# A change to a kernel

A Trainium2 kernel in Tile for eight cores. Each change is traced through the code before it is run; then its result is given, and at the end why.

## The inputs

From the reference program:

~~~python
kernel_name = 'mk_cond_seq_d2_seqx_r4_d69f15'
~~~

The reference program's inputs, by name, type and shape, before any split over the cores:

~~~text
x: bfloat16 [16, 256, 256]
cond_1024: bfloat16 [16, 256]
condB_cfgscale: bfloat16 [16]
L0_cond_norm_in_w: bfloat16 [256]
L0_cond_pre_w: bfloat16 [256, 256]
L0_cond_harm_w: bfloat16 [256, 16]
L0_cond_harm_b: bfloat16 [256]
L0_cond_style_w: bfloat16 [256, 256]
L0_cond_merge_w: bfloat16 [256, 512]
L0_cond_merge_b: bfloat16 [256]
L0_cond_ffn_w1: bfloat16 [1024, 256]
L0_cond_ffn_b1: bfloat16 [1024]
L0_cond_ffn_w2: bfloat16 [256, 1024]
L0_cond_ffn_b2: bfloat16 [256]
L0_cond_norm_out_w: bfloat16 [256]
L1_cond_W_ada: bfloat16 [256, 256]
L1_cond_b_ada: bfloat16 [256]
L1_cond_ln1_g: bfloat16 [256]
L1_cond_ln1_b: bfloat16 [256]
L1_cond_Wqkv: bfloat16 [3072, 256]
L1_cond_qn_g: bfloat16 [64]
L1_cond_qn_b: bfloat16 [64]
L1_cond_kn_g: bfloat16 [64]
L1_cond_kn_b: bfloat16 [64]
L1_cond_Wout: bfloat16 [256, 1024]
L1_cond_mlp_g: bfloat16 [256]
L1_cond_mlp_b: bfloat16 [256]
L1_cond_Wgate: bfloat16 [8, 256]
L1_cond_fc1s: bfloat16 [8, 1024, 256]
L1_cond_b1s: bfloat16 [8, 1024]
L1_cond_fc2s: bfloat16 [8, 256, 1024]
L1_cond_b2s: bfloat16 [8, 256]
~~~

## The kernel

This version passes the check below.

~~~python
import numpy as np
import ml_dtypes
import concourse.bass as bass
from concourse import mybir
from concourse.libnrt import ArmIdentity, get_fabric
F32 = mybir.dt.float32
F16 = mybir.dt.float16
BF = mybir.dt.bfloat16
AF = mybir.ActivationFunctionType
OP = mybir.AluOpType
AX = mybir.AxisListType
ENG = mybir.EngineType
GROUPS = [list(range(8))]
CORES = ("core_a", "core_b", "hbm")
NPASS = 6
CAP = 96
NPC = 2
LAG = 12
def input_shard_spec():
    return {
        "x": (CORES, None, None),
        "cond_1024": (CORES, None),
        "condB_cfgscale": (CORES,),
        "L1_cond_fc1s": (CORES, None, None),
        "L1_cond_fc2s": (CORES, None, None),
    }
def _bf(a):
    return np.ascontiguousarray(a).astype(ml_dtypes.bfloat16)
def _consts():
    p = np.arange(128)
    ident = np.eye(128, dtype=np.float32)
    cent = np.eye(128, dtype=np.float32) - (p[:, None] // 64 == p[None, :] // 64) / 64.0
    T = 256
    fold = np.zeros((T, T), np.float32)
    for t in range(T):
        for w in range(4):
            fold[min(t + w, T - 1), t] += 0.25
    fold = fold.reshape(2, 128, T).transpose(1, 0, 2).reshape(128, 2 * T)
    ones = np.ones((128, 128), np.float32)
    tri = (p[:, None] <= p[None, :]).astype(np.float32)
    sel = np.zeros((128, 16, 32), np.float32)
    selT = np.zeros((32, 16, 128), np.float32)
    for t in range(16):
        for h in range(2):
            sel[h * 64 : h * 64 + 64, t, 2 * t + h] = 1 / 64.0
            selT[2 * t + h, t, h * 64 : h * 64 + 64] = 1.0
    pos = (np.arange(T) / max(1, T - 1)).astype(np.float32)
    kf = np.arange(1, 9, dtype=np.float32)
    ang = (2.0 * np.pi * pos[:, None] * kf[None, :]).astype(np.float32)
    hst = np.stack([np.sin(ang), np.cos(ang)], -1).reshape(T, 16).astype(np.float32)
    hh = np.zeros((128, T), np.float32)
    hh[:16] = hst.T
    cb1 = np.concatenate([ident, fold, ones, hh], 1)
    iob = np.broadcast_to(np.arange(1, 129, dtype=np.float32), (128, 128))
    cb2 = np.concatenate([cent, tri, sel.reshape(128, -1), iob], 1)
    r = (p % 16).astype(np.float64)
    thr0 = (r / 16)[:, None]
    cps = np.stack([-r * 16.0 ** -(k + 1) - 16.0 ** -(k + 1) + (r * 16.0 ** -(k + 2) if k < NPASS - 1 else 0) for k in range(NPASS)], 1)
    steps = np.broadcast_to(16.0 ** -(np.arange(NPASS) + 1.0), (128, NPASS))
    cf = np.concatenate([ident, thr0, cps, steps], 1).astype(np.float32)
    maskr = ((p % 16)[:, None] == np.arange(16)[None, :]).astype(np.float16)
    return _bf(cb1), _bf(cb2), _bf(selT.reshape(32, -1)), np.ascontiguousarray(cf), np.ascontiguousarray(maskr)
def kernel(tc, ins, outs):
    nc = tc.nc
    out = outs[0]
    PE, ACT, DVE, POOL, SP = nc.tensor, nc.scalar, nc.vector, nc.gpsimd, nc.sync
    cb1_np, cb2_np, st_np, cf_np, mr_np = _consts()
    cb1_d = nc.inline_tensor(cb1_np, name="cb1")
    cb2_d = nc.inline_tensor(cb2_np, name="cb2")
    st_d = nc.inline_tensor(st_np, name="selt")
    cf_d = nc.inline_tensor(cf_np, name="cf")
    mr_d = nc.inline_tensor(mr_np, name="maskr")
    with tc.sbuf_pool(name="keep", bufs=1) as kp:
        def K(shape, dt, name):
            return kp.tile(shape, dt, name=name)
        CB1 = K([128, cb1_np.shape[1]], BF, "CB1")
        CB2 = K([128, cb2_np.shape[1]], BF, "CB2")
        CF = K([128, cf_np.shape[1]], F32, "CF")
        MR = K([128, 16], F16, "MR")
        b2all = K([8, 256], BF, "b2all")
        EXPO = K([128, 3], F32, "EXPO")
        E6, E5, ONE = EXPO[:, 0:1], EXPO[:, 1:2], EXPO[:, 2:3]
        ONEH = K([128, 128], F16, "ONEH")
        VB = K([128, 24], F32, "VB")
        B1S = K([128, 64], F32, "B1S")
        tok = K([128, 4, 264], F32, "tok")
        gm = K([128, 4, 8], F32, "gm")
        GR = K([128, 512], F32, "GR")
        WALL = K([128, 8, 4096], BF, "WALL")
        tokn = K([128, 4, 256], BF, "tokn")
        IDB, ONES, HST = CB1[:, 0:128], CB1[:, 640:768], CB1[0:16, 768:1024]
        FOLD = CB1[:, 128:640].rearrange("p (k t) -> p k t", k=2)
        CENT, TRI = CB2[:, 0:128], CB2[:, 128:256]
        SEL = CB2[:, 256:768].rearrange("p (t m) -> p t m", t=16)
        IOTAB = CB2[:, 768 : 768 + CAP]
        IDF, THR0, CPS, STEP = CF[:, 0:128], CF[:, 128:129], CF[:, 129 : 129 + NPASS], CF[:, 129 + NPASS : 129 + 2 * NPASS]
        B1, B2, BADA, LG, LB, MG, MLB = VB[:, 0:8], VB[:, 8:10], VB[:, 10:12], VB[:, 12:14], VB[:, 14:16], VB[:, 16:18], VB[:, 18:20]
        QG, QB, KG = VB[:, 20:21], VB[:, 21:22], VB[:, 22:23]
        fpool = tc.sbuf_pool(name="fr", bufs=1)
        fp = fpool.__enter__()
        fwork = tc.sbuf_pool(name="fw", bufs=2)
        wk = [fwork.__enter__()]
        front = tc.psum_pool(name="ps", bufs=1)
        ps = front.__enter__()
        share = {
            "w1_n": "a", "aT0": "a", "q0": "a", "aT1": "b", "q1": "b", "La0": "c", "k0": "c", "La1": "d", "k1": "d",
            "Lb0": "e", "vS0": "e", "Lb1": "f", "vS1": "f", "wq_n": "g", "oS0": "g", "wk_n": "h", "oS1": "h", "w1T": "i", "oT0": "i",
            "w2T": "j", "oT1": "j", "wv_n": "k", "woT": "k", "f1_n": "l", "wqT": "l", "f2_n": "m", "wkT": "m", "w2_n": "n", "wvT": "n",
            "pre_n": "o", "hn0": "o", "sty_n": "p", "hn1": "p", "gate": "q", "x11": "q",
        }
        def T(shape, dt, name):
            return fp.tile(shape, dt, name=name, tag=share.get(name, name))
        def W(shape, dt, tag, bufs=None):
            return wk[0].tile(shape, dt, name=tag, tag=tag, bufs=bufs)
        def A(shape=(128, 512), dt=F32):
            return ps.tile(list(shape), dt, name="A", tag="A", bufs=7)
        vpa = T([10, 128], BF, "vpa")
        vpb = T([23, 128], BF, "vpb")
        vpc = T([64, 128], BF, "vpc")
        cfgb = T([128, 2], BF, "cfgb")
        wrow = [T([2, 256], BF, f"wrow{b}") for b in range(2)]
        sE = [T([2, 256], BF, f"sE{b}") for b in range(2)]
        b2row = T([1, 264], BF, "b2row")
        harm = T([128, 2, 16], BF, "harm")
        wg_n = T([8, 256], BF, "wg_n")
        SELTt = T([32, 2048], BF, "SELT")
        SELT = SELTt[:].rearrange("p (t m) -> p t m", t=16)
        xt = T([128, 4, 256], BF, "xt")
        def vec(eng, tile_, row, key, n):
            eng.dma_start(out=tile_[row : row + n, :], in_=ins[key][:].rearrange("(c p) -> c p", p=128))
        def row(eng, dst, key):
            eng.dma_start(out=dst, in_=ins[key][:].rearrange("(o d) -> o d", o=1))
        def load_w(eng, name, key, ot, inn, pat="(t p) i -> p t i"):
            t = T([128, ot, inn], BF, name)
            eng.dma_start(out=t[:], in_=ins[key].rearrange(pat, p=128))
            return t
        SP.dma_start(out=xt[:], in_=ins["x"][:, :, :].rearrange("b (j p) d -> p (b j) d", p=128))
        ACT.dma_start(out=CB1[:], in_=cb1_d[:, :])
        ACT.dma_start(out=harm[:], in_=ins["L0_cond_harm_w"].rearrange("(t p) i -> p t i", p=128))
        SP.dma_start(out=vpa[0:4, :], in_=ins["cond_1024"][:, :].rearrange("b (c p) -> (b c) p", p=128))
        vec(ACT, vpa, 4, "L0_cond_norm_in_w", 2)
        vec(SP, vpa, 6, "L0_cond_harm_b", 2)
        pre_n = load_w(SP, "pre_n", "L0_cond_pre_w", 2, 256)
        sty_n = load_w(SP, "sty_n", "L0_cond_style_w", 2, 256)
        vec(POOL, vpa, 8, "L0_cond_norm_out_w", 2)
        POOL.dma_start(out=cfgb[:], in_=ins["condB_cfgscale"][:].partition_broadcast(128))
        for b in range(2):
            row(POOL, wrow[b][1:2, :], "L0_cond_merge_b")
        vec(POOL, vpb, 0, "L0_cond_ffn_b1", 8)
        vec(POOL, vpb, 8, "L0_cond_ffn_b2", 2)
        row(POOL, b2row[0:1, 0:256], "L0_cond_ffn_b2")
        vec(POOL, vpb, 10, "L1_cond_b_ada", 2)
        vec(POOL, vpb, 12, "L1_cond_ln1_g", 2)
        vec(POOL, vpb, 14, "L1_cond_ln1_b", 2)
        vec(POOL, vpb, 16, "L1_cond_mlp_g", 2)
        vec(POOL, vpb, 18, "L1_cond_mlp_b", 2)
        for i, k in enumerate(("qn_g", "qn_b", "kn_g")):
            for h in range(2):
                row(POOL, vpb[20 + i : 21 + i, h * 64 : h * 64 + 64], "L1_cond_" + k)
        mrg_n = load_w(SP, "mrg_n", "L0_cond_merge_w", 2, 512)
        SP.dma_start(out=wg_n[:], in_=ins["L1_cond_Wgate"][:, :])
        w1_n = load_w(SP, "w1_n", "L0_cond_ffn_w1", 8, 256)
        w2_n = load_w(SP, "w2_n", "L0_cond_ffn_w2", 2, 1024)
        ada_n = load_w(SP, "ada_n", "L1_cond_W_ada", 2, 256)
        SP.dma_start(out=CB2[:], in_=cb2_d[:, :])
        qkv_n = []
        for i, nm in enumerate(("wq_n", "wk_n", "wv_n")):
            t_ = T([128, 8, 256], BF, nm)
            SP.dma_start(out=t_[:], in_=ins["L1_cond_Wqkv"][i * 1024 : (i + 1) * 1024, :].rearrange("(t p) i -> p t i", p=128))
            qkv_n.append(t_)
        SP.dma_start(out=SELTt[:], in_=st_d[:, :])
        out_n = load_w(SP, "out_n", "L1_cond_Wout", 2, 1024)
        SP.dma_start(out=vpc[:], in_=ins["L1_cond_b1s"].rearrange("e (c p) -> (e c) p", p=128))
        SP.dma_start(out=b2all[:], in_=ins["L1_cond_b2s"][:, :])
        SP.dma_start(out=CF[:], in_=cf_d[:, :])
        SP.dma_start(out=MR[:], in_=mr_d[:, :])
        f1_n = load_w(SP, "f1_n", "L1_cond_fc1s", 8, 256, "e (t p) i -> p (e t) i")
        f2_n = load_w(SP, "f2_n", "L1_cond_fc2s", 2, 1024, "e (t p) i -> p (e t) i")
        flip = [0]
        def evac(dst, src, eng=None, scale=None, bias=None):
            if eng is None:
                flip[0] ^= 1
                eng = "v" if flip[0] else "s"
            if eng == "v":
                if scale is None and bias is None:
                    DVE.tensor_copy(dst, src)
                elif bias is None:
                    DVE.tensor_scalar(dst, src, scale, None, OP.mult)
                elif scale is None:
                    DVE.tensor_scalar(dst, src, bias, None, OP.add)
                else:
                    DVE.tensor_scalar(dst, src, scale, bias, OP.mult, OP.add)
            else:
                if scale is None and bias is None:
                    ACT.copy(dst, src)
                else:
                    ACT.activation(dst, src, AF.Identity, bias=0.0 if bias is None else bias, scale=1.0 if scale is None else scale)
        def transpose_rows(dst, src, ot, kc, scale=None, rhs=None, t0=0):
            step = 8 if rhs is None else 4
            for c in range(kc):
                for g in range(0, ot, step):
                    n = min(step, ot - g)
                    pt = A([128, n, 128], BF if rhs is None else F32)
                    for i in range(n):
                        blk = src[:, t0 + g + i, c * 128 : (c + 1) * 128]
                        if rhs is None:
                            PE.transpose(pt[:, i, :], blk, IDB)
                        else:
                            PE.matmul(pt[:, i, :], lhsT=blk, rhs=rhs, start=True, stop=True)
                    evac(dst[:, c, g * 128 : (g + n) * 128], pt[:].rearrange("p n o -> p (n o)"), scale=None if scale is None else scale(c))
                    yield
        def transpose_cols(dst, src, kc):
            for g in range(0, kc, 4):
                n = min(4, kc - g)
                pt = A([128, n, 256], BF)
                for i in range(n):
                    for o in range(2):
                        PE.transpose(pt[:, i, o * 128 : (o + 1) * 128], src[:, o, (g + i) * 128 : (g + i + 1) * 128], IDB)
                evac(dst[:, g : g + n, 0:256], pt[:])
                yield
        def rsqrt(dst, src, eps_, op=OP.add, tmp=None):
            tmp = dst if tmp is None else tmp
            if op == OP.max:
                DVE.tensor_scalar(tmp, src, eps_, None, op)
                ACT.activation(tmp, tmp, AF.Ln)
            else:
                ACT.activation(tmp, src, AF.Ln, bias=(E6 if eps_ == 1e-6 else E5)[0 : tmp.shape[0], :])
            ACT.activation(dst, tmp, AF.Exp, scale=-0.5)
        TABLE = "natural_log_exp_and_others"
        ACT.preload_act_table_set(TABLE)
        POOL.memset(ONEH[:], 1.0)
        DVE.memset(EXPO[:, 0:1], 1e-6)
        DVE.memset(EXPO[:, 1:2], 1e-5)
        DVE.memset(EXPO[:, 2:3], 1.0)
        for b in range(2):
            DVE.memset(sE[b][:], 1.0)
        VA = T([128, 10], F32, "VA")
        COND, NIW, HB, NOW = VA[:, 0:4], VA[:, 4:6], VA[:, 6:8], VA[:, 8:10]
        gate = T([128, 2, 256], F32, "gate")
        preT = T([128, 2, 256], BF, "preT")
        styT = T([128, 2, 256], BF, "styT")
        mrgT = T([128, 4, 256], BF, "mrgT")
        w1T = T([128, 2, 1024], BF, "w1T")
        w2T = T([128, 8, 264], BF, "w2T")
        XR = T([128, 2, 264], BF, "XR")
        WGT = XR[:, :, 256:264]
        condT = T([128, 2, 2], BF, "condT")
        tg = T([128, 2, 2], F32, "tg")
        tgR = T([128, 2, 2, 128], BF, "tgR")
        cfgh = T([128, 2], F32, "cfgh")
        omc = T([128, 2], F32, "omc")
        sh = T([128, 2, 2], F32, "sh")
        wqT = T([128, 2, 1024], BF, "wqT")
        wkT = T([128, 2, 1024], BF, "wkT")
        wvT = T([128, 2, 1024], BF, "wvT")
        woT = T([128, 8, 264], BF, "woT")
        FS = T([128, 4096], BF, "FS")
        def prep_gate():
            pv = A([128, 10], BF)
            PE.transpose(pv[:], vpa[:], IDB[0:10, 0:10])
            DVE.tensor_copy(VA[:], pv[:])
            ph = A([16, 256], BF)
            for o in range(2):
                PE.transpose(ph[:, o * 128 : (o + 1) * 128], harm[:, o, :], IDB)
            hwT = T([16, 256], BF, "hwT")
            DVE.tensor_copy(hwT[:], ph[:])
            nhb = T([128, 2], F32, "nhb")
            DVE.tensor_scalar(nhb[:], HB, -1.0, None, OP.mult)
            pg = A([128, 2, 256], F32)
            for c in range(2):
                PE.matmul(pg[:, c, :], lhsT=hwT[:, c * 128 : (c + 1) * 128], rhs=HST, start=True, stop=True)
            for c in range(2):
                ACT.activation(gate[:, c, :], pg[:, c, :], AF.Exp, bias=nhb[:, c : c + 1], scale=-1.0)
            ACT.activation(gate[:], gate[:], AF.Ln, bias=ONE)
            ACT.activation(gate[:], gate[:], AF.Exp, scale=-1.0)
            yield
            yield from transpose_rows(preT, pre_n, 2, 2, scale=lambda c: NIW[:, c : c + 1])
        def prep_target():
            yield from transpose_rows(styT, sty_n, 2, 2)
            DVE.tensor_copy(condT[:].rearrange("p c b -> p b c"), COND.rearrange("p (b c) -> p b c", b=2))
            ptg = A([128, 2, 2], F32)
            for m in range(2):
                for c in range(2):
                    PE.matmul(ptg[:, m, :], lhsT=styT[:, c, m * 128 : (m + 1) * 128], rhs=condT[:, c, :], start=(c == 0), stop=(c == 1))
            DVE.tensor_copy(tg[:], ptg[:])
            tsqb = T([128, 2, 2], BF, "tsqb")
            DVE.tensor_tensor(tsqb[:], tg[:], tg[:], OP.mult)
            pts = A([128, 2], F32)
            for c in range(2):
                PE.matmul(pts[:], lhsT=ONES, rhs=tsqb[:, c, :], start=(c == 0), stop=(c == 1))
            rnt = T([128, 2], F32, "rnt")
            rsqrt(rnt[:], pts[:], 1e-24, OP.max, rnt[:])
            DVE.tensor_scalar(cfgh[:], cfgb[:], 2.0, -2.0, OP.min, OP.max)
            DVE.tensor_scalar(cfgh[:], cfgh[:], 0.5, None, OP.mult)
            DVE.tensor_scalar(omc[:], cfgh[:], -1.0, 1.0, OP.mult, OP.add)
            DVE.scalar_tensor_tensor(rnt[:], rnt[:], -1.0, cfgh[:], OP.mult, OP.mult)
            for b in range(2):
                tgs = W([128, 2], F32, "tgs")
                DVE.tensor_scalar(tgs[:], tg[:, :, b], rnt[:, b : b + 1], None, OP.mult)
                for c in range(2):
                    DVE.tensor_scalar(tgR[:, c, b, :], ONES, tgs[:, c : c + 1], None, OP.mult)
            yield
        def prep_merge():
            yield from transpose_cols(mrgT, mrg_n, 4)
            tgb = T([128, 2, 2], BF, "tgb")
            DVE.tensor_copy(tgb[:], tg[:])
            for b in range(2):
                pr = A([1, 256], F32)
                for c in range(2):
                    PE.matmul(pr[:], lhsT=tgb[:, c, b : b + 1], rhs=mrgT[:, 2 + c, :], start=(c == 0), stop=(c == 1))
                DVE.tensor_copy(wrow[b][0:1, :], pr[:])
            yield
        def prep_ffn():
            yield from transpose_rows(w1T, w1_n, 8, 2, scale=lambda c: NOW[:, c : c + 1])
            pvb = A([128, 23], BF)
            PE.transpose(pvb[:], vpb[:], IDB[0:23, 0:23])
            DVE.tensor_copy(VB[:, 0:23], pvb[:])
            POOL.memset(XR[:], 0.0)
            pw = A([128, 2, 8], BF)
            for c in range(2):
                PE.transpose(pw[:, c, :], wg_n[:, c * 128 : (c + 1) * 128], IDB[0:8, 0:8])
            for c in range(2):
                POOL.tensor_copy(XR[:, c, c * 128 : (c + 1) * 128], IDB)
            DVE.tensor_copy(XR[:, :, 256:264], pw[:])
            yield
        def prep_ffn2():
            yield from transpose_cols(w2T, w2_n, 8)
            pwg = A([128, 8, 8], F32)
            for k in range(8):
                for c in range(2):
                    PE.matmul(pwg[:, k, :], lhsT=w2_n[:, c, k * 128 : (k + 1) * 128], rhs=WGT[:, c, :], start=(c == 0), stop=(c == 1))
            DVE.tensor_copy(w2T[:, :, 256:264], pwg[:])
            b2c = T([128, 2], BF, "b2c")
            DVE.tensor_copy(b2c[:], B2)
            pb2 = A([1, 8], F32)
            for c in range(2):
                PE.matmul(pb2[:], lhsT=b2c[:, c : c + 1], rhs=WGT[:, c, :], start=(c == 0), stop=(c == 1))
            DVE.tensor_copy(b2row[0:1, 256:264], pb2[:])
            yield
        def prep_shift():
            sg = T([128, 2, 2], F32, "sg")
            ACT.activation(sg[:], condT[:], AF.Exp, scale=-1.0)
            DVE.tensor_scalar(sg[:], sg[:], 1.0, None, OP.add)
            DVE.reciprocal(sg[:], sg[:])
            sil = T([128, 2, 2], BF, "sil")
            DVE.tensor_tensor(sil[:], sg[:], condT[:], OP.mult)
            adaT = T([128, 2, 256], BF, "adaT")
            yield from transpose_rows(adaT, ada_n, 2, 2)
            psh = A([128, 2, 2], F32)
            for m in range(2):
                for c in range(2):
                    PE.matmul(psh[:, m, :], lhsT=adaT[:, c, m * 128 : (m + 1) * 128], rhs=sil[:, c, :], start=(c == 0), stop=(c == 1))
            lbb = T([128, 2], F32, "lbb")
            DVE.tensor_tensor(lbb[:], LB, BADA, OP.add)
            for m in range(2):
                DVE.tensor_scalar(sh[:, m, :], psh[:, m, :], lbb[:, m : m + 1], None, OP.add)
            yield
        def prep_qkv():
            yield from transpose_rows(wqT, qkv_n[0], 8, 2, rhs=CENT)
            yield from transpose_rows(wkT, qkv_n[1], 8, 2, rhs=CENT)
            yield from transpose_rows(wvT, qkv_n[2], 8, 2)
        def prep_out():
            yield from transpose_cols(woT, out_n, 8)
            pwo = A([128, 8, 8], F32)
            for k in range(8):
                for c in range(2):
                    PE.matmul(pwo[:, k, :], lhsT=out_n[:, c, k * 128 : (k + 1) * 128], rhs=WGT[:, c, :], start=(c == 0), stop=(c == 1))
            DVE.tensor_copy(woT[:, :, 256:264], pwo[:])
            pvc = A([128, 64], BF)
            PE.transpose(pvc[:], vpc[:], IDB[0:64, 0:64])
            DVE.tensor_copy(B1S[:], pvc[:])
            yield
        def prep_expert():
            yield from transpose_rows(FS[:, 0:2048].rearrange("p (c h) -> p c h", c=2), f1_n, 8, 2)
            yield from transpose_cols(FS[:, 2048:4096].rearrange("p (k d) -> p k d", k=8), f2_n, 8)
            with tc.collective(replica_groups=GROUPS, shared_outs=[WALL[:]], sems=1) as cc:
                i0 = cc.remote_dma_broadcast_einops(WALL[:], FS[:], remote_sem=cc.sems[0], repeat="R p f -> S p R f")
                cc.wait_inc(cc.sems[0], i0, acquire=[WALL[:]])
            yield
        def chain(b):
            ssq, rx = (T([128, 2], F32, f"{n}{b}") for n in ("ssq", "rx"))
            La = T([128, 4, 2, 256], BF, f"La{b}")
            xn, fT, gT, gsq = (La[:, i] for i in range(4))
            for j in range(2):
                jk = W([128, 256], BF, "jk")
                ACT.activation(jk[:], xt[:, 2 * b + j, :], AF.Square, scale=1.0 / 16, accum_out=ssq[:, j : j + 1])
            rsqrt(rx[:], ssq[:], 1e-6)
            for j in range(2):
                DVE.tensor_scalar(xn[:, j, :], xt[:, 2 * b + j, :], rx[:, j : j + 1], None, OP.mult)
            xT = T([128, 2, 256], BF, f"xT{b}")
            px = A([128, 2, 256], BF)
            for c in range(2):
                for j in range(2):
                    PE.transpose(px[:, c, j * 128 : (j + 1) * 128], xt[:, 2 * b + j, c * 128 : (c + 1) * 128], IDB)
            evac(xT[:], px[:], "v")
            yield 1
            pf = A([128, 2, 256])
            for c in range(2):
                for k in range(2):
                    PE.matmul(pf[:, c, :], lhsT=xn[:, k, c * 128 : (c + 1) * 128], rhs=FOLD[:, k, :], start=(k == 0), stop=(k == 1))
            evac(fT, pf[:], "s")
            yield 1
            if b == 0:
                yield from prep_gate()
            pz = A([128, 2, 256])
            for m in range(2):
                for c in range(2):
                    PE.matmul(pz[:, m, :], lhsT=preT[:, c, m * 128 : (m + 1) * 128], rhs=fT[:, c, :], start=(c == 0), stop=(c == 1))
            DVE.tensor_tensor(gT, pz[:], gate[:], OP.mult)
            DVE.tensor_tensor(gsq, gT, gT, OP.mult)
            yield 1
            if b == 0:
                yield from prep_target()
            pd = A([128, 2, 256])
            for c in range(2):
                PE.matmul(pd[:, 0, :], lhsT=tgR[:, c, b, :], rhs=gT[:, c, :], start=(c == 0), stop=(c == 1))
            for c in range(2):
                PE.matmul(pd[:, 1, :], lhsT=ONES, rhs=gsq[:, c, :], start=(c == 0), stop=(c == 1))
            rg = W([128, 256], F32, "rg")
            rsqrt(rg[:], pd[:, 1, :], 1e-24, OP.max, rg[:])
            sc = W([128, 256], F32, "sc")
            DVE.tensor_tensor(sc[:], pd[:, 0, :], rg[:], OP.mult)
            oms = W([128, 256], BF, "oms")
            DVE.tensor_scalar(oms[:], sc[:], omc[:, b : b + 1], None, OP.add)
            DVE.tensor_scalar(sE[b][0:1, :], sc[0:1, :], -1.0, cfgh[0:1, b : b + 1], OP.mult, OP.add)
            Lb = T([128, 4, 2, 256], BF, f"Lb{b}")
            u, y, ysq, hT0 = (Lb[:, i] for i in range(4))
            DVE.tensor_tensor(u, gT, oms[:].rearrange("p (o t) -> p o t", o=1).broadcast_to([128, 2, 256]), OP.mult)
            yield 1
            if b == 0:
                yield from prep_merge()
            py = A([128, 2, 256])
            for m in range(2):
                for c in range(4):
                    PE.matmul(py[:, m, :], lhsT=mrgT[:, c, m * 128 : (m + 1) * 128], rhs=xT[:, c, :] if c < 2 else u[:, c - 2, :], start=(c == 0), stop=False)
                PE.matmul(py[:, m, :], lhsT=wrow[b][:, m * 128 : (m + 1) * 128], rhs=sE[b][:], start=False, stop=True)
            DVE.tensor_copy(y, py[:])
            ACT.activation(ysq, py[:], AF.Square, scale=1.0 / 16)
            pys = A([128, 256])
            for m in range(2):
                PE.matmul(pys[:], lhsT=ONES, rhs=ysq[:, m, :], start=(m == 0), stop=(m == 1))
            ry = W([128, 256], BF, "ry")
            ryf = W([128, 256], F32, "rg")
            rsqrt(ry[:], pys[:], 1e-6, tmp=ryf[:])
            DVE.tensor_tensor(hT0, y, ry[:].rearrange("p (o t) -> p o t", o=1).broadcast_to([128, 2, 256]), OP.mult)
            yield 1
            if b == 0:
                yield from prep_ffn()
            aT = T([128, 8, 256], BF, f"aT{b}")
            for mp in range(4):
                pa = A([128, 2, 256])
                for i in range(2):
                    m = mp * 2 + i
                    for c in range(2):
                        PE.matmul(pa[:, i, :], lhsT=w1T[:, c, m * 128 : (m + 1) * 128], rhs=hT0[:, c, :], start=(c == 0), stop=(c == 1))
                for i in range(2):
                    m = mp * 2 + i
                    ACT.activation(aT[:, m, :], pa[:, i, :], AF.Gelu, bias=B1[:, m : m + 1])
                if b == 1 and mp == 3:
                    ACT.preload_act_table_set(TABLE)
                yield 1
            if b == 0:
                yield from prep_expert()
                yield from prep_ffn2()
                yield from prep_shift()
            x1 = T([128, 2, 264], F32, f"x1{b}")
            st = T([128, 2, 6], F32, f"st{b}")
            mv = T([128, 2, 2], F32, f"mv{b}")
            r1 = T([128, 2], F32, f"r1{b}")
            hn = T([128, 2, 256], BF, f"hn{b}")
            for n in range(2):
                pn = A([128, 264], F32)
                for k in range(8):
                    PE.matmul(pn[:], lhsT=aT[:, k, n * 128 : (n + 1) * 128], rhs=w2T[:, k, :], start=(k == 0), stop=False)
                PE.matmul(pn[:], lhsT=ONES[0:1, :], rhs=b2row[:], start=False, stop=False)
                for c in range(2):
                    PE.matmul(pn[:], lhsT=xT[:, c, n * 128 : (n + 1) * 128], rhs=XR[:, c, :], start=False, stop=(c == 1))
                evac(x1[:, n, :], pn[:], "s")
                DVE.bn_stats(st[:, n, :], x1[:, n, 0:256])
                DVE.bn_aggr(mv[:, n, :], st[:, n, :])
                yield 1
            rsqrt(r1[:], mv[:, :, 1], 1e-5)
            for n in range(2):
                DVE.tensor_scalar(hn[:, n, :], x1[:, n, 0:256], mv[:, n, 0:1], r1[:, n : n + 1], OP.subtract, OP.mult)
            hT = T([128, 2, 256], BF, f"hT{b}")
            phn = A([128, 2, 256], BF)
            for c in range(2):
                for n in range(2):
                    PE.transpose(phn[:, c, n * 128 : (n + 1) * 128], hn[:, n, c * 128 : (c + 1) * 128], IDB)
            for c in range(2):
                evac(hT[:, c, :], phn[:, c, :], "v", scale=LG[:, c : c + 1], bias=sh[:, c, b : b + 1])
            yield 1
            if b == 0:
                yield from prep_qkv()
            qh = T([128, 8, 256], BF, f"q{b}")
            kh = T([128, 8, 256], BF, f"k{b}")
            def qk(tp):
                return (qh if tp < 4 else kh)[:, 2 * (tp % 4) : 2 * (tp % 4) + 2, :]
            pvar = ps.tile([32, 256], F32, name="V", tag="V", bufs=1)
            sqs = []
            def variance(tp):
                for i in range(2):
                    PE.matmul(pvar[:], lhsT=SEL[:, 2 * tp + i, :], rhs=sqs[tp][:, i, :], start=(tp == 0 and i == 0), stop=(tp == 7 and i == 1))
            for tp in range(8):
                wt = wqT if tp < 4 else wkT
                pq = A([128, 2, 256])
                for i in range(2):
                    m = (tp % 4) * 2 + i
                    for c in range(2):
                        PE.matmul(pq[:, i, :], lhsT=wt[:, c, m * 128 : (m + 1) * 128], rhs=hT[:, c, :], start=(c == 0), stop=(c == 1))
                evac(qk(tp), pq[:], "s")
                sq = W([128, 2, 256], BF, "sq", 3)
                DVE.tensor_tensor(sq[:], qk(tp), qk(tp), OP.mult)
                sqs.append(sq)
                if tp:
                    variance(tp - 1)
                yield 1
            variance(7)
            rB = T([32, 256], BF, f"rB{b}")
            rBf = W([32, 256], F32, "rBf", 1)
            rsqrt(rB[:], pvar[:], 1e-5, tmp=rBf[:])
            vS = T([128, 2, 16, 66], BF, f"vS{b}")
            POOL.memset(vS[:, :, :, 64:66], 1.0)
            for n in range(2):
                for hf in range(2):
                    pvv = A([128, 8, 64], F32)
                    for c in range(2):
                        PE.matmul(pvv[:].rearrange("p h d -> p (h d)"), lhsT=hT[:, c, n * 128 : (n + 1) * 128], rhs=wvT[:, c, hf * 512 : (hf + 1) * 512], start=(c == 0), stop=(c == 1))
                    evac(vS[:, n, hf * 8 : (hf + 1) * 8, 0:64], pvv[:])
                    yield 1
            oS = T([128, 2, 1024], BF, f"oS{b}")
            def scale_pair(tp):
                pb = A([128, 2, 256])
                for i in range(2):
                    PE.matmul(pb[:, i, :], lhsT=SELT[:, 2 * tp + i, :], rhs=rB[:], start=True, stop=True)
                v_ = qk(tp)
                DVE.scalar_tensor_tensor(v_, pb[:], QG if tp < 4 else KG, v_, OP.mult, OP.mult)
                if tp < 4:
                    DVE.tensor_scalar(v_, v_, QB, None, OP.add)
            Ps = {}
            def attend(t):
                s = [A([128, 2, 256]) for _ in range(2)]
                for mt in range(2):
                    for hh in range(2):
                        PE.matmul(
                            s[hh][:, mt, :],
                            lhsT=kh[hh * 64 : hh * 64 + 64, t, mt * 128 : (mt + 1) * 128],
                            rhs=qh[hh * 64 : hh * 64 + 64, t, :],
                            start=True, stop=True,
                        )
                P = W([128, 2, 2, 256], BF, "P", 3)
                for hh in range(2):
                    ACT.activation(P[:, hh], s[hh][:], AF.Exp, scale=0.125)
                Ps[t] = P
            def weigh(t):
                P = Ps[t]
                po = A([128, 2, 2, 66], F32)
                for nt in range(2):
                    for hh in range(2):
                        for mt in range(2):
                            PE.matmul(
                                po[:, nt, hh, :],
                                lhsT=P[:, hh, mt, nt * 128 : (nt + 1) * 128],
                                rhs=vS[:, mt, 2 * t + hh, :],
                                start=(mt == 0), stop=(mt == 1),
                            )
                rz = W([128, 2, 2, 1], F32, "rz", 3)
                DVE.reciprocal(rz[:], po[:, :, :, 64:65])
                for nt in range(2):
                    DVE.tensor_tensor(
                        oS[:, nt, t * 128 : (t + 1) * 128].rearrange("p (h d) -> p h d", h=2),
                        po[:, nt, :, 0:64], rz[:, nt, :, :].broadcast_to([128, 2, 64]), OP.mult)
            scale_pair(0)
            scale_pair(4)
            yield 1
            for t in range(8):
                attend(t)
                if t % 2 == 0 and t < 6:
                    scale_pair(t // 2 + 1)
                    scale_pair(t // 2 + 5)
                yield 1
                if t:
                    weigh(t - 1)
                    yield 1
            weigh(7)
            yield 1
            if b == 0:
                yield from prep_out()
            oT = T([128, 8, 256], BF, f"oT{b}")
            for t in range(0, 8, 4):
                pt = A([128, 4, 256], BF)
                for i in range(4):
                    for n in range(2):
                        PE.transpose(pt[:, i, n * 128 : (n + 1) * 128], oS[:, n, (t + i) * 128 : (t + i + 1) * 128], IDB)
                evac(oT[:, t : t + 4, :], pt[:])
                yield 1
            for n in range(2):
                pw_ = A([128, 264], F32)
                for t in range(8):
                    PE.matmul(pw_[:], lhsT=oT[:, t, n * 128 : (n + 1) * 128], rhs=woT[:, t, :], start=(t == 0), stop=(t == 7))
                DVE.tensor_tensor(tok[:, 2 * b + n, :], pw_[:], x1[:, n, :], OP.add)
                yield 1
            B = slice(2 * b, 2 * b + 2)
            L = tok[:, B, 256:264]
            mx = T([128, 2, 1], F32, f"mx{b}")
            DVE.tensor_reduce(mx[:], L, AX.X, OP.max)
            ge = T([128, 2, 8], F32, f"ge{b}")
            DVE.tensor_tensor(ge[:], L, mx[:].broadcast_to([128, 2, 8]), OP.subtract)
            ACT.activation(ge[:], ge[:], AF.Exp)
            gs = T([128, 2, 1], F32, f"gs{b}")
            DVE.tensor_reduce(gs[:], ge[:], AX.X, OP.add)
            DVE.reciprocal(gs[:], gs[:])
            DVE.tensor_tensor(gm[:, B, :], ge[:], gs[:].broadcast_to([128, 2, 8]), OP.mult)
            grep = T([128, 2, 8, 16], F32, f"grep{b}")
            pgr = A([128, 2, 128], F32)
            for n in range(2):
                DVE.tensor_copy(grep[:, n], gm[:, 2 * b + n, :].rearrange("p (e o) -> p e o", o=1).broadcast_to([128, 8, 16]))
                PE.transpose(pgr[:, n, :], grep[:, n].rearrange("p e r -> p (e r)"), IDF)
            DVE.tensor_copy(GR[:, b * 256 : (b + 1) * 256], pgr[:].rearrange("p n t -> p (n t)"))
            for n in range(2):
                DVE.bn_stats(st[:, n, :], tok[:, 2 * b + n, 0:256])
                DVE.bn_aggr(mv[:, n, :], st[:, n, :])
            rsqrt(r1[:], mv[:, :, 1], 1e-5)
            for n in range(2):
                DVE.tensor_scalar(tokn[:, 2 * b + n, :], tok[:, 2 * b + n, 0:256], mv[:, n, 0:1], r1[:, n : n + 1], OP.subtract, OP.mult)
            yield 1
        order = tc.manual_schedule(engines={ENG.PE, ENG.Activation, ENG.DVE})
        order.__enter__()
        c0, c1 = chain(0), chain(1)
        ahead = behind = 0
        live0 = live1 = True
        while live0 or live1:
            if live0:
                u = next(c0, "end")
                live0 = u != "end"
                ahead += u == 1
            if (ahead >= (1 if behind < 9 else LAG) or not live0) and live1:
                live1 = next(c1, "end") != "end"
                ahead -= 1
                behind += 1
        order.__exit__(None, None, None)
        front.__exit__(None, None, None)
        fwork.__exit__(None, None, None)
        fpool.__exit__(None, None, None)
        with (
            tc.sbuf_pool(name="bk", bufs=1, reuse_waits="tile") as bp,
            tc.sbuf_pool(name="bw", bufs=2, reuse_waits="tile") as bw,
            tc.psum_pool(name="pt", bufs=1, reuse_waits="tile") as pq2,
        ):
            wk[0] = bw
            def Q(shape, dt=F32):
                return pq2.tile(list(shape), dt, name="Q", tag="Q", bufs=3)
            def T(shape, dt, name):
                return bp.tile(shape, dt, name=name)
            V16 = T([128, 512], F32, "V16")
            THR = T([128, 8], F32, "THR")
            every = T([128, 8, 4, 256], BF, "every")
            wal = [WALL[:, e] for e in range(8)]
            with tc.collective(replica_groups=GROUPS, shared_outs=[V16[:], THR[:], every[:]], sems=2 + NPC) as cc:
                i0 = cc.remote_dma_broadcast_einops(V16[:], GR[:], remote_sem=cc.sems[0], rearrange="R (S c) f -> S (R c) f", sizes={"c": 16})
                cc.wait_inc(cc.sems[0], i0, acquire=[V16[:]])
                base = T([128, NPASS + 1], F32, "base")
                part = T([128, NPASS + 1], F32, "part")
                thr = T([128, 1], F32, "thr")
                DVE.tensor_copy(base[:, 0:1], THR0)
                DVE.memset(part[:, 0:1], 0.0)
                for k in range(NPASS):
                    jk = W([128, 512], BF, "jv")
                    cnt = W([128, 1], F32, "cnt")
                    DVE.scalar_tensor_tensor(jk[:], V16[:], part[:, k : k + 1], base[:, k : k + 1].broadcast_to([128, 512]), OP.subtract, OP.is_ge, accum_out=cnt[:])
                    cm = W([128, 16], F16, "cm")
                    DVE.tensor_scalar(cm[:], MR[:], cnt[:], None, OP.mult)
                    pc = Q([128, 16])
                    PE.matmul(pc[:], lhsT=ONEH[:], rhs=cm[:], start=True, stop=True)
                    jn = W([128, 16], F32, "jn")
                    DVE.scalar_tensor_tensor(base[:, k + 1 : k + 2], base[:, k : k + 1], part[:, k : k + 1], CPS[:, k : k + 1], OP.add, OP.add)
                    DVE.scalar_tensor_tensor(jn[:], pc[:], 512.0, STEP[:, k : k + 1].broadcast_to([128, 16]), OP.is_ge, OP.mult, accum_out=part[:, k + 1 : k + 2])
                DVE.tensor_tensor(thr[:], base[:, NPASS : NPASS + 1], part[:, NPASS : NPASS + 1], OP.add)
                i1 = cc.remote_dma_broadcast_einops(THR[:], thr[:], remote_sem=cc.sems[1], repeat="R p f -> S p (R f)")
                cc.wait_inc(cc.sems[1], i1, acquire=[THR[:]])
                mskf = T([128, 4, 8], F32, "mskf")
                mskb = T([128, 4, 8], BF, "mskb")
                thb = THR[:].rearrange("p (o e) -> p o e", o=1).broadcast_to([128, 4, 8])
                DVE.tensor_tensor(mskb[:], gm[:], thb, OP.is_ge)
                DVE.tensor_tensor(mskf[:], gm[:], thb, OP.is_ge)
                ppos = Q([128, 4, 8])
                PE.matmul(ppos[:], lhsT=TRI, rhs=mskb[:], start=True, stop=False)
                for n in range(1, 4):
                    PE.matmul(ppos[:, n:4], lhsT=ONES, rhs=mskb[:, 0 : 4 - n], start=False, stop=(n == 3))
                pos = T([128, 4, 8], F32, "pos")
                DVE.tensor_tensor(pos[:], ppos[:], mskf[:], OP.mult)
                gmm = T([128, 4, 8], BF, "gmm")
                POOL.tensor_tensor(gmm[:], gm[:], mskf[:], OP.mult)
                acc = [pq2.tile([128, 2, 256], F32, name=f"acc{i}", tag=f"acc{i}", bufs=1) for i in range(2)]
                xsT, hg, STs = {}, {}, {}
                def stage_a(e):
                    S = W([128, 4, CAP], BF, "S1", 2)
                    Sw = W([128, 4, CAP], BF, "Sw", 2)
                    for n in range(4):
                        DVE.tensor_scalar(S[:, n, :], IOTAB, pos[:, n, e : e + 1], None, OP.is_equal)
                    for n in range(4):
                        DVE.tensor_scalar(Sw[:, n, :], IOTAB, pos[:, n, e : e + 1], gm[:, n, e : e + 1], OP.is_equal, OP.mult)
                    px_ = Q([128, 2, CAP])
                    for c in range(2):
                        for n in range(4):
                            PE.matmul(px_[:, c, :], lhsT=tokn[:, n, c * 128 : (c + 1) * 128], rhs=S[:, n, :], start=(n == 0), stop=(n == 3))
                    xs = W([128, 2, CAP], BF, "xs", 2)
                    for c in range(2):
                        DVE.tensor_scalar(xs[:, c, :], px_[:, c, :], MG[:, c : c + 1], MLB[:, c : c + 1], OP.mult, OP.add)
                    xsT[e] = xs
                    pst = Q([CAP, 4, 128], BF)
                    for n in range(4):
                        PE.transpose(pst[:, n, :], Sw[:, n, :], IDB)
                    ST = W([CAP, 512], BF, "ST", 3)
                    ACT.copy(ST[:], pst[:].rearrange("p n t -> p (n t)"))
                    STs[e] = ST
                def stage_b(e):
                    g = W([128, 8, CAP], BF, "hg", 2)
                    for hf in range(2):
                        ph_ = pq2.tile([128, 4, CAP], F32, name="H", tag="H", bufs=3)
                        for i in range(4):
                            m = hf * 4 + i
                            for c in range(2):
                                PE.matmul(ph_[:, i, :], lhsT=wal[e][:, c * 1024 + m * 128 : c * 1024 + (m + 1) * 128], rhs=xsT[e][:, c, :], start=(c == 0), stop=(c == 1))
                        hb = W([128, 4, CAP], F32, "hb", 2)
                        DVE.tensor_tensor(hb[:], ph_[:], B1S[:, e * 8 + hf * 4 : e * 8 + hf * 4 + 4].rearrange("p (m o) -> p m o", o=1).broadcast_to([128, 4, CAP]), OP.add)
                        ACT.activation(g[:, hf * 4 : hf * 4 + 4, :], hb[:], AF.Gelu_apprx_tanh)
                    hg[e] = g
                def stage_c(e):
                    py_ = Q([CAP, 256])
                    for k in range(8):
                        PE.matmul(py_[:], lhsT=hg[e][:, k, :], rhs=wal[e][:, 2048 + k * 256 : 2048 + (k + 1) * 256], start=(k == 0), stop=(k == 7))
                    Y = W([CAP, 256], BF, "Y", 2)
                    evac(Y[:], py_[:], "v" if e % 2 else "s")
                    for n in range(4):
                        PE.matmul(acc[n // 2][:, n % 2, :], lhsT=STs[e][:, n * 128 : (n + 1) * 128], rhs=Y[:], start=False, stop=(e == 7 and n % 2 == 1))
                stage_a(0)
                stage_a(1)
                pgm = Q([8, 4, 128], BF)
                for n in range(4):
                    PE.transpose(pgm[:, n, :], gmm[:, n, :], IDB)
                gmT = T([8, 4, 128], BF, "gmT")
                ACT.copy(gmT[:], pgm[:])
                for n in range(4):
                    PE.matmul(acc[n // 2][:, n % 2, :], lhsT=gmT[:, n, :], rhs=b2all[:], start=(n % 2 == 0), stop=False)
                for e in range(8):
                    stage_b(e)
                    if e + 2 < 8:
                        stage_a(e + 2)
                    stage_c(e)
                FO = T([128, 4, 256], BF, "FO")
                for n in range(4):
                    DVE.tensor_tensor(FO[:, n, :], acc[n // 2][:, n % 2, :], tok[:, n, 0:256], OP.add)
                per = 4 // NPC
                ov = out[:, :, :].flatten_outer_dims().rearrange("(r j p) d -> p r j d", r=8, p=128)
                place = {}
                for q in range(512):
                    a_ = ArmIdentity(q, n=512)
                    place[(a_.node_id_4, a_.logical)] = a_.pa
                fab = get_fabric()
                for arm in tc.SwitchCoreId([ENG.Pool, ENG.SP, ENG.Activation]):
                    me = arm.logical % 8
                    root = place[(arm.node_id_4, arm.logical - me)]
                    mask = fab.get_dma_mask(arm.pa.rid, int(arm.pa.se_id), root.rid, int(root.se_id))
                    if me:
                        for q in range(NPC):
                            cc.remote_dma(every[:, me, q * per : (q + 1) * per, :], FO[:, q * per : (q + 1) * per, :], remote_sem=cc.sems[2 + q], pid=root.pnc, routing_id=root.rid, dma_engine_mask=mask)
                    else:
                        total = 0
                        for r in range(1, 8):
                            o = place[(arm.node_id_4, arm.logical + r)]
                            total += fab.get_dma_mask(o.rid, int(o.se_id), root.rid, int(root.se_id)).bit_count()
                        SP.dma_start(out=ov[:, 0], in_=FO[:])
                        for q in range(NPC):
                            cc.wait_inc(cc.sems[2 + q], total, acquire=[every[:, :, q * per : (q + 1) * per, :]])
                            for h, eng in ((0, SP), (1, ACT)):
                                lo, hi = (1, 4) if h == 0 else (4, 8)
                                for j in range(q * per, (q + 1) * per):
                                    eng.dma_start(out=ov[:, lo:hi, j], in_=every[:, lo:hi, j])
~~~

## The check

Each version is built for the chip and then run in the instruction-level simulator with its race detector on. The run must end, and the outputs must be finite and agree with the reference within bounds. A version can fail by a data race, a semaphore race, a deadlock, NaN or inf, wrong values, a read of memory that it has not written, or a refusal by the build. The simulator fills memory that was never written with NaN and refuses most reads of bytes that still belong to an earlier tile. Tile gives a tile its slot at its first write; tiles of one tag take their slots in the order in which the code first writes them, while other ready work may be reordered; a deadlock over slots is found when the kernel is built. The race detector takes semaphore waits and drains, with what follows from them, as order. Queue order serves between TensorE's matmuls and transposes, except in the row-tile case below; on another engine it does not order a compute instruction's write after an earlier compute instruction's read, whatever the distance. It also counts as data races, when nothing orders them, two engines on one PSUM bank and 32-partition quadrant, reads included; two matmuls from different row tiles of one tiling mode into one bank and quadrant; and two Pool instructions in which different Q7 cores both read or both write the same 16 partitions, the cores being counted from each operand's start partition. A wait on an engine's compute instruction covers its earlier compute instructions. Most reads of SBUF or PSUM bytes last written under another tensor's name are refused, padding included.

## Change 1, to the kernel above

~~~diff
--- before.py
+++ after.py
@@ -16,6 +16,7 @@
 CAP = 96
 NPC = 2
 LAG = 12
+RATE = 1
 def input_shard_spec():
     return {
         "x": (CORES, None, None),
@@ -95,7 +96,7 @@
         IOTAB = CB2[:, 768 : 768 + CAP]
         IDF, THR0, CPS, STEP = CF[:, 0:128], CF[:, 128:129], CF[:, 129 : 129 + NPASS], CF[:, 129 + NPASS : 129 + 2 * NPASS]
         B1, B2, BADA, LG, LB, MG, MLB = VB[:, 0:8], VB[:, 8:10], VB[:, 10:12], VB[:, 12:14], VB[:, 14:16], VB[:, 16:18], VB[:, 18:20]
-        QG, QB, KG = VB[:, 20:21], VB[:, 21:22], VB[:, 22:23]
+        QB = VB[:, 20:21]
         fpool = tc.sbuf_pool(name="fr", bufs=1)
         fp = fpool.__enter__()
         fwork = tc.sbuf_pool(name="fw", bufs=2)
@@ -115,7 +116,7 @@
         def A(shape=(128, 512), dt=F32):
             return ps.tile(list(shape), dt, name="A", tag="A", bufs=7)
         vpa = T([10, 128], BF, "vpa")
-        vpb = T([23, 128], BF, "vpb")
+        vpb = T([21, 128], BF, "vpb")
         vpc = T([64, 128], BF, "vpc")
         cfgb = T([128, 2], BF, "cfgb")
         wrow = [T([2, 256], BF, f"wrow{b}") for b in range(2)]
@@ -124,6 +125,7 @@
         harm = T([128, 2, 16], BF, "harm")
         wg_n = T([8, 256], BF, "wg_n")
         SELTt = T([32, 2048], BF, "SELT")
+        gains = T([32, 2, 64], BF, "gains")
         SELT = SELTt[:].rearrange("p (t m) -> p t m", t=16)
         xt = T([128, 4, 256], BF, "xt")
         def vec(eng, tile_, row, key, n):
@@ -154,9 +156,11 @@
         vec(POOL, vpb, 14, "L1_cond_ln1_b", 2)
         vec(POOL, vpb, 16, "L1_cond_mlp_g", 2)
         vec(POOL, vpb, 18, "L1_cond_mlp_b", 2)
-        for i, k in enumerate(("qn_g", "qn_b", "kn_g")):
+        for i, k in enumerate(("qn_b",)):
             for h in range(2):
                 row(POOL, vpb[20 + i : 21 + i, h * 64 : h * 64 + 64], "L1_cond_" + k)
+        for i, k in enumerate(("qn_g", "kn_g")):
+            POOL.dma_start(out=gains[:, i, :], in_=ins["L1_cond_" + k][:].partition_broadcast(32))
         mrg_n = load_w(SP, "mrg_n", "L0_cond_merge_w", 2, 512)
         SP.dma_start(out=wg_n[:], in_=ins["L1_cond_Wgate"][:, :])
         w1_n = load_w(SP, "w1_n", "L0_cond_ffn_w1", 8, 256)
@@ -300,8 +304,7 @@
                 for c in range(2):
                     DVE.tensor_scalar(tgR[:, c, b, :], ONES, tgs[:, c : c + 1], None, OP.mult)
             yield
-        def prep_merge():
-            yield from transpose_cols(mrgT, mrg_n, 4)
+        def prep_row():
             tgb = T([128, 2, 2], BF, "tgb")
             DVE.tensor_copy(tgb[:], tg[:])
             for b in range(2):
@@ -311,10 +314,9 @@
                 DVE.tensor_copy(wrow[b][0:1, :], pr[:])
             yield
         def prep_ffn():
-            yield from transpose_rows(w1T, w1_n, 8, 2, scale=lambda c: NOW[:, c : c + 1])
-            pvb = A([128, 23], BF)
-            PE.transpose(pvb[:], vpb[:], IDB[0:23, 0:23])
-            DVE.tensor_copy(VB[:, 0:23], pvb[:])
+            pvb = A([128, 21], BF)
+            PE.transpose(pvb[:], vpb[:], IDB[0:21, 0:21])
+            DVE.tensor_copy(VB[:, 0:21], pvb[:])
             POOL.memset(XR[:], 0.0)
             pw = A([128, 2, 8], BF)
             for c in range(2):
@@ -359,6 +361,11 @@
             yield from transpose_rows(wqT, qkv_n[0], 8, 2, rhs=CENT)
             yield from transpose_rows(wkT, qkv_n[1], 8, 2, rhs=CENT)
             yield from transpose_rows(wvT, qkv_n[2], 8, 2)
+        def prep_gains():
+            for i in range(2):
+                v_ = SELTt[:, i * 1024 : (i + 1) * 1024].rearrange("p (a d) -> p a d", d=64)
+                DVE.tensor_tensor(v_, v_, gains[:, i : i + 1, :].broadcast_to([32, 16, 64]), OP.mult)
+            yield
         def prep_out():
             yield from transpose_cols(woT, out_n, 8)
             pwo = A([128, 8, 8], F32)
@@ -377,6 +384,30 @@
                 i0 = cc.remote_dma_broadcast_einops(WALL[:], FS[:], remote_sem=cc.sems[0], repeat="R p f -> S p R f")
                 cc.wait_inc(cc.sems[0], i0, acquire=[WALL[:]])
             yield
+        def background():
+            yield from transpose_cols(mrgT, mrg_n, 4)
+            yield "merge"
+            yield from transpose_rows(w1T, w1_n, 8, 2, scale=lambda c: NOW[:, c : c + 1])
+            yield from prep_ffn()
+            yield "ffn"
+            yield from prep_ffn2()
+            yield from prep_shift()
+            yield "ffn2"
+            yield from prep_qkv()
+            yield from prep_gains()
+            yield "qkv"
+            yield from prep_out()
+            yield "out"
+            yield from prep_expert()
+            yield "expert"
+        bg = background()
+        done = set()
+        def fill(n):
+            for _ in range(n):
+                done.add(next(bg, "end"))
+        def need(name):
+            while name not in done:
+                fill(1)
         def chain(b):
             ssq, rx = (T([128, 2], F32, f"{n}{b}") for n in ("ssq", "rx"))
             La = T([128, 4, 2, 256], BF, f"La{b}")
@@ -428,7 +459,8 @@
             DVE.tensor_tensor(u, gT, oms[:].rearrange("p (o t) -> p o t", o=1).broadcast_to([128, 2, 256]), OP.mult)
             yield 1
             if b == 0:
-                yield from prep_merge()
+                need("merge")
+                yield from prep_row()
             py = A([128, 2, 256])
             for m in range(2):
                 for c in range(4):
@@ -444,8 +476,7 @@
             rsqrt(ry[:], pys[:], 1e-6, tmp=ryf[:])
             DVE.tensor_tensor(hT0, y, ry[:].rearrange("p (o t) -> p o t", o=1).broadcast_to([128, 2, 256]), OP.mult)
             yield 1
-            if b == 0:
-                yield from prep_ffn()
+            need("ffn")
             aT = T([128, 8, 256], BF, f"aT{b}")
             for mp in range(4):
                 pa = A([128, 2, 256])
@@ -459,10 +490,7 @@
                 if b == 1 and mp == 3:
                     ACT.preload_act_table_set(TABLE)
                 yield 1
-            if b == 0:
-                yield from prep_expert()
-                yield from prep_ffn2()
-                yield from prep_shift()
+            need("ffn2")
             x1 = T([128, 2, 264], F32, f"x1{b}")
             st = T([128, 2, 6], F32, f"st{b}")
             mv = T([128, 2, 2], F32, f"mv{b}")
@@ -490,8 +518,7 @@
             for c in range(2):
                 evac(hT[:, c, :], phn[:, c, :], "v", scale=LG[:, c : c + 1], bias=sh[:, c, b : b + 1])
             yield 1
-            if b == 0:
-                yield from prep_qkv()
+            need("qkv")
             qh = T([128, 8, 256], BF, f"q{b}")
             kh = T([128, 8, 256], BF, f"k{b}")
             def qk(tp):
@@ -534,7 +561,7 @@
                 for i in range(2):
                     PE.matmul(pb[:, i, :], lhsT=SELT[:, 2 * tp + i, :], rhs=rB[:], start=True, stop=True)
                 v_ = qk(tp)
-                DVE.scalar_tensor_tensor(v_, pb[:], QG if tp < 4 else KG, v_, OP.mult, OP.mult)
+                DVE.tensor_tensor(v_, pb[:], v_, OP.mult)
                 if tp < 4:
                     DVE.tensor_scalar(v_, v_, QB, None, OP.add)
             Ps = {}
@@ -584,8 +611,7 @@
                     yield 1
             weigh(7)
             yield 1
-            if b == 0:
-                yield from prep_out()
+            need("out")
             oT = T([128, 8, 256], BF, f"oT{b}")
             for t in range(0, 8, 4):
                 pt = A([128, 4, 256], BF)
@@ -634,10 +660,13 @@
                 u = next(c0, "end")
                 live0 = u != "end"
                 ahead += u == 1
+                fill(RATE)
             if (ahead >= (1 if behind < 9 else LAG) or not live0) and live1:
                 live1 = next(c1, "end") != "end"
                 ahead -= 1
                 behind += 1
+                fill(RATE)
+        need("expert")
         order.__exit__(None, None, None)
         front.__exit__(None, None, None)
         fwork.__exit__(None, None, None)
~~~

### Trace

1. Hunks in order.
- `RATE = 1` is a new constant.
- `QG, QB, KG` becomes `QB = VB[:, 20:21]`, and `vpb` shrinks from 23 rows to 21.
- New tile `gains` [32, 2, 64] BF in `fp`, with its own tag.
- Vector loads: only `qn_b` goes to `vpb` row 20; `qn_g` and `kn_g` go to `gains` by two POOL DMAs.
- `prep_merge` becomes `prep_row` and loses the `mrgT` transposes. `prep_ffn` loses the `w1T` transposes and uses 21 rows.
- `prep_gains` multiplies `SELTt` in place on DVE.
- `background()` chains mrgT, w1T, ffn, ffn2, shift, qkv, gains, out, expert; `fill` and `need` advance it.
- `chain` replaces most of the `if b == 0: yield from prep_...` blocks by `need(...)`. `prep_expert` moves from before `prep_ffn2` to the end.
- `scale_pair` multiplies by `pb` only.
- The driver loop calls `fill(RATE)` after each chain step and `need("expert")` at the end.
- The `share` table has no hunk.

2. Does the gain folding keep the values? SELT column index is t*128 + h*64 + d. Columns 0 to 1023 hold t = 0..7, which `scale_pair` uses for tp 0..3 through `2 * tp + i`, so they are the q tiles. The view `"p (a d) -> p a d"` with d=64 is [32, 16, 64], and `gains[:, i : i + 1, :]` broadcasts to it. i=0 is `qn_g` over q; i=1 is `kn_g` over k. Each selector entry 1.0 becomes gain[d], so `pb` = r * gain, and `DVE.tensor_tensor(v_, pb[:], v_, OP.mult)` gives what the three-factor product gave, up to bf16 rounding of a gain already loaded as bf16. It has one PSUM input and one SBUF input, which the Trainium skill's PSUM page allows on VectorE. The `need("qkv")` trace places the multiplication ahead of every `scale_pair`. Values agree.

3. Are the 21 rows written before the transpose? Rows 0..7, 8..9, 10..11, up to 18..19 come from `vec`, and row 20 from two `row` calls of 64 columns. That is 21 rows, read as `vpb[:]` with `IDB[0:21, 0:21]`. `VB[:, 0:21]` covers every remaining slice, the last being `QB`. Closed by the count.

4. Now the driver loop, by hand.
- Trip 1: `next(c0)` runs to the yield after `xT`; u = 1, `ahead` = 1. `fill(1)` runs `transpose_cols(mrgT, mrg_n, 4)`, one group of four, and yields. Since `behind` is 0, `ahead >= 1` holds, so `next(c1)` runs, then `fill(1)` yields `"merge"`.
- Trip 2: `next(c0)` issues `pf` and `fT`. `fill(1)` enters `transpose_rows(w1T, w1_n, 8, 2, scale=lambda c: NOW[:, c : c + 1])` for c = 0 and traces its evacuation with `NOW[:, 0:1]`, that is `VA[:, 8:9]`.
- Trip 3: only here does `next(c0)` enter `prep_gate`, whose `DVE.tensor_copy(VA[:], pv[:])` is the first write of `VA`.

5. What covers that read of `VA`? The old code ran the w1T transposes in `prep_ffn`, long after `prep_gate`. The new trace has the reader one trip earlier than the writer, and no other line writes `VA`. It is therefore a read of bytes not yet written. A dependency tracked from trace order would make the later copy wait for the read, not the reverse. This is a real fault, but the memory content becomes visible in the simulator, if the build gets that far.

6. Shared slots with the moved blocks. `fp` has `bufs=1`, so a tag with two tiles has one slot, and the second tile's first write needs every accessor of the first to be done.
- "a": `w1_n`, then `aT0`. The w1T transposes precede `need("ffn")`'s return, and `aT0` follows. Closes.
- "n": `w2_n`, then `wvT`. `prep_ffn2` reads `w2_n` before `prep_qkv`. Closes.
- "k": `wv_n`, then `woT`. `prep_qkv` before `prep_out`. Closes.
- "g", "h": `wq_n` and `wk_n` are read in `prep_qkv`; `oS0` and `oS1` come after `need("qkv")`. Closes.
- "l" and "m": `"f1_n": "l", "wqT": "l"` and `"f2_n": "m", "wkT": "m"`. These need the expert block's place.

7. Tag "l" followed through. `f1_n` takes the slot by its load, `load_w(SP, "f1_n", ...)`. Its only readers are the transposes in `prep_expert`: `transpose_rows(FS[:, 0:2048]..., f1_n, 8, 2)`. In the old trace those ran at chain 0's expert step, before `prep_qkv`. In `background()` the order is `yield from prep_qkv()`, then `prep_gains`, `prep_out`, and only then `prep_expert`. So the first evacuation into `wqT` waits for the release of `f1_n`, which waits for PE transposes traced later.

8. Could those transposes go first? `order = tc.manual_schedule(engines={ENG.PE, ENG.Activation, ENG.DVE})` fixes the order on PE, ACT and DVE. `transpose_rows(wqT, ..., rhs=CENT)` uses step 4, so it produces four groups, each one `A` tile; its evacuations sit on DVE and ACT. Blocked there, the `A` tiles, `bufs=7`, never empty. Further on, PE must run chain 0's `pq` matmuls with `lhsT=wt[:, c, ...]` from `wqT`, or stall on an `A` slot, ahead of the `f1_n` transposes. Even where a `fill` runs qkv early, `prep_expert` stays behind it in the same generator.

9. The cycle: write of `wqT` needs release of `f1_n`; release needs the `prep_expert` transposes on PE; those stand in PE order behind work that needs the evacuations of `wqT`. `wkT` against `f2_n` repeats it on tag "m". No slot count or engine choice opens it, because `fp` gives one slot per tag. The cycle holds on every schedule.

10. Remaining places, briefly. The collective in `prep_expert` still runs before the front pools close, because `need("expert")` precedes `order.__exit__`. `XR` is memset on POOL and partly rewritten with the same neighbours as before. `gains` adds 256 bytes per partition.

11. Ranking. Two faults stand: the early read of `VA`, and the slot cycle on "l" and "m". The cycle is found when the kernel is built, before any byte is read in the simulator, and is certain. The early `VA` read would be the failure only if it were refused ahead of slot allocation, which no printed line shows. Forecast: the build finds a deadlock over the slot of `f1_n` and `wqT`.

Verdict before the run: it deadlocks (chance of passing: 2 in 100).

### Result

The version deadlocked.

~~~text
concourse.bass_interp.DeadlockException: Deadlock detected!
Tile vS0_879 (needed by I-880, InstMemset from kernel.py::550) is waiting for a slot of tag 'e' of pool 'fr' (bufs=1); all of that tag's slots are held by Lb0_460.
Tile wqT_208 (needed by I-483, InstTensorCopy from kernel.py::199) is waiting for a slot of tag 'l' of pool 'fr' (bufs=1); all of that tag's slots are held by f1_n_183.
Tile vS1_1134 (needed by I-1135, InstMemset from kernel.py::550) is waiting for a slot of tag 'f' of pool 'fr' (bufs=1); all of that tag's slots are held by Lb1_476.
If the tiles on a line above must be live at the same time, raise bufs= for their tag or give some of them another tag.
Core 0, ins I-511, InstTensorCopy from kernel.py::469 deadlocked waiting for instruction I-499, InstTensorCopy from kernel.py::190 to start in instruction I-511
Core 0, ins I-512, InstActivation from kernel.py::470 deadlocked waiting for instruction I-511, InstTensorCopy from kernel.py::469 to complete in instruction I-512
Core 0, ins I-512, InstActivation from kernel.py::470 deadlocked waiting for instruction I-483, InstTensorCopy from kernel.py::199 to start in instruction I-512
Core 0, ins I-514, InstMatmult from kernel.py::473 deadlocked waiting for instruction I-512, InstActivation from kernel.py::470 to complete in instruction I-514
Core 0, ins I-515, InstMatmult from kernel.py::473 deadlocked waiting for instruction I-512, InstActivation from kernel.py::470 to complete in instruction I-515
Core 0, ins I-515, InstMatmult from kernel.py::473 deadlocked waiting for instruction I-514, InstMatmult from kernel.py::473 to start in instruction I-515
Core 0, ins I-518, InstActivation from kernel.py::231 deadlocked waiting for instruction I-515, InstMatmult from kernel.py::473 to complete in instruction I-518
Core 0, ins I-518, InstActivation from kernel.py::231 deadlocked waiting for instruction I-512, InstActivation from kernel.py::470 to start in instruction I-518
[cut]
~~~

## Trying a fix

Step 9 found this: wqT_208, needed by I-483, waits for tag 'l', held by f1_n_183. Putting prep_expert before prep_qkv frees 'l' and 'm' without more SBUF. Step 5's early VA read is mended too, with its twin: prep_shift reads condT at fill 10, trip 7; prep_target writes it in trip 9.

~~~diff
--- before.py
+++ after.py
@@ -261,7 +261,4 @@
         FS = T([128, 4096], BF, "FS")
         def prep_gate():
-            pv = A([128, 10], BF)
-            PE.transpose(pv[:], vpa[:], IDB[0:10, 0:10])
-            DVE.tensor_copy(VA[:], pv[:])
             ph = A([16, 256], BF)
             for o in range(2):
@@ -282,5 +279,4 @@
         def prep_target():
             yield from transpose_rows(styT, sty_n, 2, 2)
-            DVE.tensor_copy(condT[:].rearrange("p c b -> p b c"), COND.rearrange("p (b c) -> p b c", b=2))
             ptg = A([128, 2, 2], F32)
             for m in range(2):
@@ -386,4 +382,8 @@
             yield
         def background():
+            pv = A([128, 10], BF)
+            PE.transpose(pv[:], vpa[:], IDB[0:10, 0:10])
+            DVE.tensor_copy(VA[:], pv[:])
+            DVE.tensor_copy(condT[:].rearrange("p c b -> p b c"), COND.rearrange("p (b c) -> p b c", b=2))
             yield from transpose_cols(mrgT, mrg_n, 4)
             yield "merge"
@@ -394,4 +394,6 @@
             yield from prep_shift()
             yield "ffn2"
+            yield from prep_expert()
+            yield "expert"
             yield from prep_qkv()
             yield from prep_gains()
@@ -399,6 +401,4 @@
             yield from prep_out()
             yield "out"
-            yield from prep_expert()
-            yield "expert"
         bg = background()
         done = set()
~~~

The readers of f1_n and f2_n now stand before the writes of wqT and wkT in trace order. VA and condT are written in fill 1, before fills 3 and 10 and before prep_gate. The other shared tags keep their first tile's readers ahead of the next tile's write, and no tile is added, so no space is. The remaining risk is a hidden fault in the gain loads or the broadcast, which this build never reached in simulation. Chance of passing: 86 in 100.

The patched version passed the check.

The pass confirms that no slot cycle is left and that the values agree; it was not run on a chip. The patch cures the fault. It gives up `prep_expert`'s place at the end of `background()`; separate tags for `wqT` and `wkT` in `share` would keep that place for 8192 more bytes per partition. The moved `VA` and `condT` writes were not run alone, so that either was needed is not proven.

## Why change 1 failed

`fr` has `bufs=1`, so a later tile of a tag needs every reader of the earlier one finished, and `manual_schedule` keeps those readers in trace order on PE. Before the change, `prep_expert` was traced ahead of `prep_qkv`, which protected the sharing. The early reads have their own rule: Tile orders a read only after writes traced before it, and `prep_gate` and `prep_target` once preceded their readers.

On a chip. The build stops while the instructions are being ordered, so no program exists and nothing reaches a chip.

The trace in hindsight. The forecast was right. Steps 7 to 9 decided it; the pair on tag "m" in step 9 is not run alone. One sentence of step 9 is false: "No slot count or engine choice opens it". The message itself offers a larger `bufs=` for the tag, and a second slot on "l" would let `wqT` be written while `f1_n` is still held.

Step 11 is false: "Two faults stand". The right count is three, the third being the early read of `condT` in `prep_shift`.

Step 5's early `VA` read recounts correctly (read in trip 2, written in trip 3); its effect is not run. The patched version has neither early read, since both writes stand at the head of `background()`.

To carry over. When preparation blocks are moved into one background sequence under a manual engine order, check for every tag with more tiles than slots that no access of an earlier tile stands, in a fixed engine order, behind work that needs the write of the tile that takes its slot. Outside a `tc.block()`, `If`, `Switch` or `SwitchCoreId` arm, loop or `tile_critical` section, tracing all those accesses before the later tile's first write is enough. Then count, trip by trip, that each moved read still follows its first write.
